# A change to a kernel

A Trainium2 kernel in raw Bass. Each change is traced through the code before it is run; then its result is given, and at the end why.

## The inputs

From the reference program:

~~~python
kernel_name = 'mk_hybrid_d1_jaxref_r8_fd46b3'
~~~

The reference program's inputs, by name, type and shape:

~~~text
L0_attn_a_X: float32 [1, 2048, 128]
L0_attn_a_Wq: float32 [4, 128, 128]
L0_attn_a_Wk: float32 [4, 128, 128]
L0_attn_a_Wv: float32 [4, 128, 128]
L0_attn_a_Wg: float32 [4, 128, 128]
L0_attn_a_Wo: float32 [4, 128, 128]
L0_attn_a_W1: float32 [4, 128, 256]
L0_attn_a_W2: float32 [4, 256, 128]
L0_attn_a_ln_scale: float32 [128]
L0_attn_a_ln_bias: float32 [128]
L0_attn_a_gn_scale: float32 [4, 128]
L0_attn_a_gn_bias: float32 [4, 128]
L0_attn_b_conv_w: float32 [128, 1, 4]
L0_attn_b_conv_b: float32 [128]
L0_attn_b_qk_w: float32 [256, 128]
L0_attn_b_v_w: float32 [256, 128]
L0_attn_b_g_w: float32 [256, 128]
L0_attn_b_g_b: float32 [256]
L0_attn_b_o_w: float32 [128, 256]
L0_attn_b_ln_g: float32 [128]
L0_attn_b_ln_b: float32 [128]
L0_attn_b_freqs: float32 [16, 16]
L0_attn_b_gamma: float32 [16, 1, 1]
L0_ffn_gate_w: float32 [8, 128]
L0_ffn_shared_gate: float32 [256, 128]
L0_ffn_shared_up: float32 [256, 128]
L0_ffn_shared_down: float32 [128, 256]
L0_ffn_r_gate: float32 [8, 256, 128]
L0_ffn_r_up: float32 [8, 256, 128]
L0_ffn_r_down: float32 [8, 128, 256]
~~~

## The kernel

This version passes the check below. Parts that the changes do not touch are left out, as marked.

~~~python
from contextlib import ExitStack
import numpy as np
import concourse.bass as bass
from concourse import mybir
ALU = mybir.AluOpType
ACT = mybir.ActivationFunctionType
AX = mybir.AxisListType
F32 = mybir.dt.float32
I32 = mybir.dt.int32
P = 128
T = 2048
NCH = T // P
D = 128
LAYERS, HEADS, DH, FA = 4, 8, 16, 256
QUARTER = HEADS // 2
GROUPS = NCH // 2
STEPS = LAYERS * GROUPS
EPS = 1e-5
RING = 4
# ... lines 20 to 30 left out
    earlier = (np.arange(P)[:, None] < np.arange(P)[None, :]).astype(np.float32)
# ... lines 32 to 35 left out
def retention_tables():
    gam = (np.float32(1.0) - np.exp(np.linspace(np.log(1 / 32), np.log(1 / 64), HEADS))
           .astype(np.float32)).astype(np.float64)
    inv = (np.float32(1.0) / np.power(np.float32(10000.0), np.arange(0, DH, 2, dtype=np.float32)
                                      / np.float32(DH))).astype(np.float32)
# ... lines 41 to 45 left out
    ct = np.zeros((T, 2, HEADS, DH // 2, 2))
    st = np.zeros((T, 2, HEADS, DH // 2, 2))
# ... lines 48 to 53 left out
    head = np.arange(D) // DH
# ... lines 55 to 59 left out
    eye = np.eye(P, dtype=np.float32)
    small = np.concatenate([eye, causal, block, hm, dec, routing_tables()], 1).astype(np.float32)
    return rot, np.ascontiguousarray(small)
def wait(eng, sem, value):
    if isinstance(value, int) and value <= 0:
        return
    eng.wait_ge(sem, value)
# ... lines 67 to 70 left out
def build(nc, a, outs):
    ctx = ExitStack()
    with ctx:
# ... lines 74 to 81 left out
        eye, causal, block = small[:, 0:P], small[:, P:2 * P], small[:, 2 * P:3 * P]
        headmask = small[:, 3 * P:3 * P + QUARTER]
        decay = small[:, 3 * P + QUARTER:3 * P + QUARTER + NCH]
        banks = ctx.enter_context(nc.psum_tensor("banks", [P, 8, 512], F32))
        at = 3 * P + QUARTER + NCH
        route = {}
        for name, n in (("earlier", P), ("ones", P), ("rev", EXPERTS), ("tile_no", TILES),
                        ("restart", EXPERTS * NCH)):
            route[name] = small[:, at:at + n]
            at += n
        ffn_w = {
            "gate": sb("gate_sb", [P, EXPERTS]),
# ... lines 94 to 104 left out
        retention(nc, a, xin, resid, stats, (eye, causal, block, headmask, decay), small, banks,
# ... lines 106 to 108 left out
        ow = {"qk": sb("qk_sb", [P, 256]), "v": sb("v_sb", [P, 2, P]), "g": sb("g_sb", [P, 2, P]),
# ... lines 110 to 112 left out
        with ExitStack() as scratch:
            tables = OscillatorTables(nc, a, tabs, ow, sem, scratch)
            ffn(nc, 0, xin, stats, ffn_w, rows_in, rows_back, token_ids, eye, route, banks, loaded_ffn,
                ffn_sems, tables, None)
        oscillator(nc, a, xin, stats, eye, banks, ow, tabs, ffn_sems)
        ffn(nc, 1, xin, stats, ffn_w, rows_in, rows_back, token_ids, eye, route, banks, loaded_ffn,
            ffn_sems, None, outs)
def rsqrt_steps(eng, v, y, tmp, chain, count, done, out):
    n = count + 1
    eng.tensor_scalar(y.bitcast(I32), v.bitcast(I32), -0.5, SEED, ALU.mult, ALU.add).then_inc(chain, 1)
# ... lines 123 to 144 left out
    eng.scalar_tensor_tensor(out=out, in0=tmp, scalar=5 * STEP_SCALE ** 4, in1=y, op0=ALU.add,
# ... lines 146 to 150 left out
def retention(nc, a, xin, resid, out_stats, consts, small, banks, loaded_x, loaded_small, ffn_w, rows_in,
              token_ids, loaded_ffn):
    eye, causal, block, headmask, decay = consts
    ctx = ExitStack()
    with ctx:
# ... lines 156 to 159 left out
        wqkvg = sb("wqkvg", [P, LAYERS, 4, D])
        wo = sb("wo", [P, LAYERS, D])
        w1 = sb("w1", [P, LAYERS, FA])
        w2 = sb("w2", [P, LAYERS, 2, D])
        rot = sb("rot", [P, 2, NCH, 256])
        lnsb = sb("lnsb", [P, 2])
        gn = sb("gn", [P, 2, LAYERS])
        stats = sb("stats", [P, 4, 6])
        mv = sb("mv", [P, 20, 2])
# ... lines 169 to 179 left out
        xzT = sb("xzT", [P, 4, P])
        cosq = sb("cosq", [P, 2, 256])
        sinq = sb("sinq", [P, 2, 256])
        qk = sb("qk", [P, RING, 2, 2, D])
        qkT = sb("qkT", [P, RING, 2, 2, P])
        qexp = sb("qexp", [P, 2, 2, QUARTER, P])
        ve = sb("ve", [P, RING, 2, 4, 2, 2, DH])
        th = sb("th", [P, RING, 2 * P])
        gate = sb("gate", [P, GROUPS, 2 * P])
# ... lines 189 to 191 left out
        yT = sb("yT", [P, 2, P])
        yc = sb("yc", [P, RING, 2, D])
        sq = sb("sq", [P, 2, D])
        ynT = sb("ynT", [P, 2 * P])
        gyT = sb("gyT", [P, 2, P])
        hT = sb("hT", [P, 2, 2 * P])
        vmean = sb("vmean", [P, LAYERS, HEADS])
        zero_rows = sb("zero_rows", [P, TILES, ROW])
        b_qk, b_vg = banks[:, 0, :], banks[:, 1, :]
        b_att = banks[:, 2:4, :].rearrange("p b (h n) -> p (b h) n", n=P)
        b_y, b_sum, b_xz, b_t = banks[:, 4, :], banks[:, 5, :], banks[:, 6, :], banks[:, 7, :]
        s = {n: sem(n) for n in (
            "loaded_early_x", "loaded_early_rot", "loaded_first", "loaded_w", "loaded_ids", "zeroed", "halved",
            "start_chain", "start_rs", "resid_init",
            "qk_ready", "vg_ready", "qkt_ready", "att_ready", "kv_ready", "y_ready", "ytok_ready",
            "gyt_ready", "wo_ready", "xzt_ready", "w1_ready", "w2_ready",
            "v_mean", "v_centred",
            "qkT_sb", "qexp_act", "att_raw", "yT_sb", "yc_sb", "sq_ready", "ynT_sb", "xzT_sb", "v_sb",
            "hT_sb",
            "rot_sum", "att_masked_rest",
            "rot_ready", "gate_ready", "att_masked", "kv_taken", "state_ready",
            "var_ready", "bn_stats_done", "bn_aggr_done", "rs_chain", "rs_ready", "xz_ready",
            "yn_ready", "gy_ready", "yr_ready", "x_next", "joined")}
# ... lines 215 to 217 left out
        def pair(t, g):
            p2 = (g & (GROUPS - 1)) * 2
            return t[:, bass.ds(p2, 2), :]
        def layer(g):
            return (g >> 3) & (LAYERS - 1)
        LAG = 7
        def run(step):
            def go(eng):
                for t in range(STEPS + LAG):
                    step(t, t % RING, lambda n: 0 <= t - n < STEPS)
            return go
        with nc.Block() as blk:
            @blk.sync
            def _(sp):
                x_by_chunk = a["X"].rearrange("b (c p) d -> p (b c) d", p=P)
                sp.dma_start(xin[:, 0:EARLY], x_by_chunk[:, 0:EARLY]).then_inc(s["loaded_early_x"], 16)
                sp.dma_start(small[:], a["small"]).then_inc(loaded_small, 16)
                for n, name in enumerate(("Wq", "Wk", "Wv", "Wg")):
                    sp.dma_start(wqkvg[:, 0, n, :], a[name][0]).then_inc(s["loaded_first"], 16)
                for at in range(EARLY, NCH, 4):
                    sp.dma_start(rot[:, :, at:at + 4], a["rot"][:, :, at:at + 4]).then_inc(s["loaded_w"], 16)
                for n, name in enumerate(("Wq", "Wk", "Wv", "Wg")):
                    sp.dma_start(wqkvg[:, 1:, n, :], a[name][1:].rearrange("l c d -> c l d")) \
                      .then_inc(s["loaded_w"], 16)
                sp.dma_start(wo[:], a["Wo"].rearrange("l c d -> c l d")).then_inc(s["loaded_w"], 16)
                sp.dma_start(w1[:], a["W1"].rearrange("l c f -> c l f")).then_inc(s["loaded_w"], 16)
                sp.dma_start(w2[:], a["W2"].rearrange("l (f c) d -> c l f d", c=P)).then_inc(s["loaded_w"], 16)
                sp.dma_start(ffn_w["gate"][:], a["gateT"]).then_inc(loaded_ffn, 16)
# ... lines 246 to 254 left out
            def _(act):
                act.dma_start(lnsb[:, 0:1], a["ln_scale"].rearrange("(c o) -> c o", o=1)) \
                   .then_inc(s["loaded_first"], 16)
                act.dma_start(lnsb[:, 1:2], a["ln_bias"].rearrange("(c o) -> c o", o=1)) \
                   .then_inc(s["loaded_first"], 16)
                act.dma_start(xin[:, EARLY:], a["X"].rearrange("b (c p) d -> p (b c) d", p=P)[:, EARLY:]) \
                   .then_inc(loaded_x, 16)
                act.dma_start(rot[:, :, 0:EARLY], a["rot"][:, :, 0:EARLY]).then_inc(s["loaded_early_rot"], 16)
                for n, name in enumerate(("gn_scale", "gn_bias")):
                    act.dma_start(gn[:, n], a[name]).then_inc(s["loaded_w"], 16)
                act.wait_ge(s["loaded_first"], 16 * N_FIRST)
                def raw_scores(g, c):
                    wait(act, s["y_ready"], 2 * g + c - 1)
                    wait(act, s["att_ready"], 2 * g + c + 1)
# ... lines 269 to 283 stand in the diff
                        wait(act, s["gyt_ready"], g + 1)
                        wait(act, s["gy_ready"], g)
                        act.activation(ynT[:], b_xz[:, 0:256], ACT.Identity,
                                       scale=gn[:, 0, layer(g):layer(g) + 1],
                                       bias=gn[:, 1, layer(g):layer(g) + 1]).then_inc(s["ynT_sb"], 1)
                    if on(2):
                        g, v = t - 2, (u - 2) % RING
                        wait(act, s["qkt_ready"], g + 1)
# ... lines 292 to 299 stand in the diff
                        wait(act, s["att_ready"], 2 * g - 2)
                        for hd in range(QUARTER):
# ... lines 302 to 325 stand in the diff
                        for c in range(2):
                            src = b_vg[:, c * P:c * P + P].rearrange("p (q j d) -> p q j d", q=4, j=2)
                            dst = ve[:, v, c].rearrange("p q e j d -> p q (e j) d")[:, :, 0:4:3, :]
                            act.activation(dst, src, ACT.Copy)
# ... lines 330 to 341 stand in the diff
                pool.memset(ve[:], 0.0).then_inc(s["zeroed"], 1)
                pool.memset(state[:], 0.0).then_inc(s["zeroed"], 1)
                pool.memset(zero_rows[:, :, 0:D], 0.0).then_inc(s["zeroed"], 1)
                pool.wait_ge(loaded_small, 16)
                def masked(g, c):
                    wait(pool, s["att_raw"], 2 * g + c + 1)
                    pool.tensor_tensor(att[:, c, HALF:HEADS], att[:, c, HALF:HEADS],
                                       spread(causal.unsqueeze(1), 1, HALF), ALU.mult) \
                        .then_inc(s["att_masked_rest"], 1)
                def step(t, u, on):
                    if t == 4:
                        pool.wait_ge(s["loaded_ids"], 16)
# ... lines 354 to 361 stand in the diff
                    if on(1):
                        g, v = t - 1, (u - 1) % RING
                        wait(pool, s["rot_ready"], g + 1)
                        wait(pool, s["kv_ready"], g - 3)
                        wait(pool, s["qkt_ready"], g - 3)
                        pool.tensor_tensor(qk[:, v].rearrange("p a b c -> p (a b c)"),
                                           cosq[:].rearrange("p a b -> p (a b)"),
# ... lines 369 to 375 stand in the diff
                pe.wait_ge(s["loaded_first"], 16 * N_FIRST)
                pe.wait_ge(loaded_small, 16)
                pe.wait_ge(s["zeroed"], 2)
                def scores(g, v, c):
                    wait(pe, s["qexp_act"], g + 1)
                    wait(pe, s["att_raw"], 2 * g + c)
                    wait(pe, s["att_masked"], 2 * g + c)
                    for hh in range(2):
                        rows = slice(64 * hh, 64 * hh + 64)
                        ins = pe.matmul(b_att[:, 4 * hh:4 * hh + 4, :], qkT[rows, v, 1, c],
                                        qexp[rows, v % 2, c], start=True, stop=True)
                    ins.then_inc(s["att_ready"], 1)
                def outputs(g, v, c):
                    wait(pe, s["state_ready"], 2 * g + c)
                    if c == 0:
                        wait(pe, s["yc_sb"], g)
                    wait(pe, s["att_masked_rest"], 2 * g + c + 1)
                    wait(pe, s["att_masked"], 2 * g + c + 1)
                    out = b_y[:, c * P:c * P + P]
                    pe.matmul(out, state[:, c], qkT[:, v, 0, c], start=True, stop=False,
                              skip_group_check=True)
                    for e in range(2):
                        for q in range(4):
                            ins = pe.matmul(out[32 * q:32 * q + 32, :],
                                            ve[:, v, c, q, e].rearrange("p j d -> p (j d)"),
                                            att[:, c, 2 * q + e, :], start=False, stop=(e == 1),
# ... lines 402 to 455 stand in the diff
                            wait(pe, s["ynT_sb"], t - 4)
                        wait(pe, s["xz_ready"], t + 1)
                        for n in range(lo, hi):
                            ins = pe.transpose(b_xz[:, n * P:n * P + P], xz[:, n], eye)
# ... lines 460 to 466 stand in the diff
                                            wo[:, layer(g), :], start=True, stop=True)
                        ins.then_inc(s["wo_ready"], 1)
                    if on(3):
                        wait(pe, s["yT_sb"], t - 2)
# ... lines 471 to 478 stand in the diff
                            pe.matmul(b_vg[:, c * P:c * P + P], xzT[:, c], wqkvg[:, layer(t), 2, :],
# ... lines 480 to 505 stand in the diff
                dve.memset(mv[:], 1.0).then_inc(s["start_chain"], 1)
                dve.memset(vv[:], 1.0).then_inc(s["start_chain"], 1)
                dve.wait_ge(s["start_chain"], 2)
                def input_statistics(part, lo, hi, links):
                    for c in range(lo, hi):
# ... lines 511 to 513 left out
                    for c in range(lo, hi):
# ... lines 515 to 517 left out
                    dve.tensor_scalar(v0[:, lo:hi], mv0[:, lo:hi, 1], EPS, None, ALU.add) \
                       .then_inc(s["start_chain"], 1)
                    dve.wait_ge(s["start_chain"], links + 3)
                    rsqrt(dve, v0[:, lo:hi], y0[:, lo:hi], t0[:, lo:hi], s["start_chain"], links + 3,
                          s["start_rs"], rs0[:, lo:hi])
                def normalise_input(part, lo, hi):
                    dve.wait_ge(s["start_rs"], part + 1)
                    for c in range(lo, hi):
# ... lines 526 to 529 left out
                def centre_values(part, lo, hi):
                    wv = wqkvg[:, lo:hi, 2, :].rearrange("p l (a d) -> p l a d", d=DH)
                    mean = vmean[:, lo:hi]
                    dve.tensor_reduce(mean, wv, AX.X, ALU.add).then_inc(s["v_mean"], 1)
                    dve.wait_ge(s["v_mean"], part + 1)
                    for l in range(lo, hi):
                        ins = dve.scalar_tensor_tensor(
                            out=wqkvg[:, l, 2, :].rearrange("p (a d) -> p a d", d=DH),
                            in0=spread(vmean[:, l].unsqueeze(2), 2, DH), scalar=-1.0 / DH,
                            in1=wqkvg[:, l, 2, :].rearrange("p (a d) -> p a d", d=DH),
                            op0=ALU.mult, op1=ALU.add)
# ... lines 541 to 547 left out
                def masked(g, c):
                    wait(dve, s["y_ready"], 2 * g + c - 1)
                    wait(dve, s["att_ready"], 2 * g + c + 1)
                    dve.tensor_tensor(att[:, c, 0:HALF], b_att[:, 0:HALF],
                                      spread(causal.unsqueeze(1), 1, HALF), ALU.mult).then_inc(s["att_masked"], 1)
                def chunk_decay(g, c):
                    return decay[:, bass.ds((g & (GROUPS - 1)) * 2 + c, 1)]
                def keys_values(g, c):
                    wait(dve, s["state_ready"], 2 * g + c - 1)
                    wait(dve, s["kv_ready"], g + 1)
                    dve.scalar_tensor_tensor(out=kvm[:, c], in0=b_t[:, c * P:c * P + P],
                                             scalar=chunk_decay(g, c), in1=block,
                                             op0=ALU.mult, op1=ALU.mult).then_inc(s["kv_taken"], 1)
                def new_state(g, c):
                    wait(dve, s["kv_taken"], 2 * g + c + 1)
                    wait(dve, s["state_ready"], 2 * g + c)
                    wait(dve, s["y_ready"], 2 * g + c)
                    dve.scalar_tensor_tensor(out=state[:, 1 - c], in0=state[:, c],
                                             scalar=chunk_decay(g, c), in1=kvm[:, c],
                                             op0=ALU.mult, op1=ALU.add).then_inc(s["state_ready"], 1)
                def gates(g, v):
                    wait(dve, s["v_sb"], g + 1)
                    dve.scalar_tensor_tensor(
                        out=gate[:, g % GROUPS], in0=th[:, v], scalar=1.0, in1=b_vg[:, 256:512],
                        op0=ALU.add, op1=ALU.mult).then_inc(s["gate_ready"], 1)
                def mlp_added(g):
                    wait(dve, s["w2_ready"], g + 1)
                    x0 = pair(resid, g)
                    dve.tensor_tensor(x0, b_sum[:, 0:256].rearrange("p (c d) -> p c d", c=2), x0,
                                      ALU.add).then_inc(s["x_next"], 1)
                def rotate_cos(g):
                    wait(dve, s["rot_sum"], g)
                    wait(dve, s["qk_ready"], g + 1)
                    p2 = (g & (GROUPS - 1)) * 2
                    dve.tensor_tensor(cosq[:], b_qk.rearrange("p (c n) -> p c n", c=2),
                                      rot[:, 0, bass.ds(p2, 2), :], ALU.mult)
                def rotate_sin(g):
                    p2 = (g & (GROUPS - 1)) * 2
                    other = b_qk.rearrange("p (n e) -> p n e", e=2)[:, :, ::-1]
                    dve.tensor_tensor(
                        sinq[:].rearrange("p c (n e) -> p (c n) e", e=2), other,
                        rot[:, 1].rearrange("p c (n e) -> p (c n) e", e=2)[:, bass.ds(p2 * P, 256), :],
                        ALU.mult).then_inc(s["rot_ready"], 1)
                def step(t, u, on):
# ... lines 592 to 598 left out
                        dve.wait_ge(s["loaded_w"], 16 * N_W)
                        centre_values(1, 1, LAYERS)
                    lo, hi = (0 if on(0) else 2), (4 if on(6) else 2)
                    if on(6):
                        g = t - 6
                        x2 = pair(resid, g)
# ... lines 605 to 612 stand in the diff
                            ins = dve.bn_stats(stats[:, c], resid[:, bass.ds((t & 7) * 2 + c, 1), :])
                    if on(6):
                        wait(dve, s["yr_ready"], t - 5)
                        for c in range(2):
                            ins = dve.bn_stats(stats[:, 2 + c],
# ... lines 618 to 632 stand in the diff
                    if on(4):
                        wait(dve, s["var_ready"], t - 3)
                    dve.tensor_scalar(vv[:], mv[:, :, 1], EPS, None, ALU.add).then_inc(s["rs_chain"], 1)
# ... lines 636 to 646 stand in the diff
                    next(newton)
                    if on(3):
                        keys_values(t - 3, 1)
# ... lines 650 to 660 stand in the diff
                        for n in range(lo, hi):
                            g = t if n < 2 else t - 6
                            ins = dve.tensor_scalar(xz[:, n], resid[:, bass.ds((g & 7) * 2 + n % 2, 1), :],
# ... lines 664 to 685 stand in the diff
                            p2 = slice(2 * g, 2 * g + 2)
                            dve.tensor_tensor(xin[:, p2], xin[:, p2], resid[:, p2], ALU.add) \
                               .then_inc(s["joined"], 1)
                            dve.wait_ge(s["joined"], g + 1)
                            for c in range(2 * g, 2 * g + 2):
                                dve.bn_stats(out_stats[:, c], xin[:, c])
                run(step)(dve)
def ffn_semaphores(nc, ctx):
# ... lines 694 to 700 left out
    ring = {n: [ctx.enter_context(nc.semaphore(f"ffn_{n}{r}")) for r in range(RING)]
# ... lines 702 to 710 left out
def ffn(nc, call, x, stats, w, rows_in, rows_back, token_ids, eye, route, banks, loaded_ffn, sems, tables,
# ... lines 712 to 714 left out
    with ctx:
        def sb(name, shape, dt=F32):
            return ctx.enter_context(nc.sbuf_tensor(f"ffn{call}_{name}", shape, dt))
        mv = sb("mv", [P, NCH, 2])
# ... lines 719 to 743 left out
        hr = sb("hr", [P, RING, FE])
        yt = sb("yt", [P, RING, D])
# ... lines 746 to 749 left out
        stored_before = call * 16 * TILES // RING
        def run(step):
            def go(eng):
                for t in range(TILES + LAG):
                    step(t, t % RING, t // RING, lambda lag: 0 <= t - lag < TILES)
            return go
        with nc.Block() as blk:
            @blk.sync
            def _(sp):
# ... lines 759 to 761 left out
                def step(t, u, k, on):
                    if on(0):
                        v = t % XT_RING
                        if t >= XT_RING:
                            sp.wait_ge(stored[u], stored_before + (t - XT_RING) // RING * 16 + 16)
# ... lines 767 to 770 left out
                for r in range(RING):
                    sp.wait_ge(stored[r], stored_before + 16 * TILES // RING)
# ... lines 773 to 784 left out
            def _(pool):
# ... lines 786 to 795 left out
                for j in range(TILES):
                    pool.wait_ge(s["yt_ready"], j + 1)
                    token = xt[:, j % XT_RING, D:ROW].bitcast(mybir.dt.uint32)
                    pool.indirect_dma_start(
                        rows_back, bass.IndirectOffsetOnAxis(ap=token, axis=0),
                        yt[:, j % RING], None).then_inc(stored[j % RING], 16)
            @blk.scalar
            def _(act):
                for b in range(NCH // 4):
                    act.wait_ge(s["xnT_psum"], b + 1)
                    act.activation(xnT[:, 4 * b:4 * b + 4].rearrange("p a b -> p (a b)"), banks[:, b, :],
                                   ACT.Copy).then_inc(s["xnT_ready"], 1)
                act.wait_ge(s["top_ready"], 1)
                act.activation(score[:], top_logit[:], ACT.Tanh, scale=0.5).then_inc(s["score_tanh"], 1)
# ... lines 810 to 816 left out
                def weights(t):
                    e = act.value_load(expert_of[0:1, t:t + 1], min_val=0, max_val=EXPERTS - 1)
                    wait(act, s["y_psum"], t - WT_RING + 1)
                    act.activation(wt[:, t % WT_RING, 0:ACT_COLS], w["routed"][:, bass.ds(e, 1), 0:ACT_COLS],
                                   ACT.Copy).then_inc(s["wt_ready"], 1)
                for t in range(AHEAD):
                    weights(t)
                def step(t, u, k, on):
                    if on(0):
# ... lines 826 to 828 left out
                        act.activation(xtT[:, v], banks[:, v, 0:P], ACT.Copy).then_inc(s["xtT_ready"], 1)
# ... lines 830 to 841 left out
            def _(pe):
                pe.wait_ge(loaded_ffn, 16 * LOADS)
                def transposes(b):
                    for c in range(4 * b, 4 * b + 4):
                        pe.wait_ge(s["xn_ready"], c + 1)
                        ins = pe.transpose(banks[:, b, (c % 4) * P:(c % 4) * P + P], xn[:, c], eye)
                    ins.then_inc(s["xnT_psum"], 1)
                def logits(b):
                    pe.wait_ge(s["xnT_ready"], b + 1)
                    for c in range(4 * b, 4 * b + 4):
                        ins = pe.matmul(banks[:, 4, c * EXPERTS:(c + 1) * EXPERTS], xnT[:, c], w["gate"][:],
# ... lines 853 to 893 left out
                def step(t, u, k, on):
                    if on(0):
# ... lines 896 to 898 left out
                        pe.transpose(banks[:, v, 0:P], xt[:, t % XT_RING, 0:D], eye).then_inc(s["xt_psum"], 1)
# ... lines 900 to 910 left out
                    if on(3):
# ... lines 912 to 914 left out
                        for f in range(2):
                            ins = pe.matmul(banks[:, 4 + v, 0:P], hr[:, j % RING, f * P:f * P + P],
# ... lines 917 to 921 left out
            def _(dve):
                for c in range(NCH):
                    ins = dve.bn_aggr(mv[:, c], stats[:, c])
                ins.then_inc(s["aggr_done"], 1)
                dve.wait_ge(s["aggr_done"], 1)
                dve.tensor_scalar(var[:], mv[:, :, 1], EPS, None, ALU.add).then_inc(s["rs_chain"], 1)
# ... lines 928 to 930 left out
                for c in range(NCH):
                    dve.tensor_scalar(xn[:, c], x[:, c], mv[:, c, 0:1], rs[:, c:c + 1],
# ... lines 933 to 943 left out
                dve.tensor_reduce(top_logit[:], logits, AX.X, ALU.max).then_inc(s["top_ready"], 1)
# ... lines 945 to 957 left out
                def shared_add(b):
                    dve.wait_ge(s["shared_ready"], b + 1)
                    part = x[:, BLK * b:BLK * b + BLK]
                    dve.tensor_tensor(part, part, banks[:, 6, :].rearrange("p (c d) -> p c d", c=BLK),
                                      ALU.add).then_inc(s["shared_added"], 1)
# ... lines 963 to 1013 left out
                def step(t, u, k, on):
                    if on(1):
                        j, v = t - 1, (u + 1) % 2
                        wait(dve, s["silr_ready"], j + 1)
                        wait(dve, s["y_psum"], j - RING + 1)
                        dve.tensor_tensor(hr[:, j % RING], silr[:, v], banks[:, 2 + v, FE:2 * FE], ALU.mult) \
                           .then_inc(s["hr_ready"], 1)
                    if on(3):
                        j, v, r = t - 3, (u + 1) % 2, (u - 3) % RING
                        wait(dve, s["y_psum"], j + 1)
                        wait(dve, stored[r], stored_before + j // RING * 16)
# ... lines 1025 to 1031 left out
                for b in range(NCH // BLK):
                    part = slice(BLK * b, BLK * b + BLK)
                    dve.wait_ge(gathered[b], 16)
                    dve.tensor_tensor(x[:, part], x[:, part], yg[:, part], ALU.add).then_inc(s["added"], 1)
# ... lines 1036 to 1039 left out
def oscillator(nc, a, x, stats, eye, banks, w, tabs, ffn_sems):
# ... lines 1041 to 1045 left out
    with ctx:
# ... lines 1047 to 1049 left out
        mv = sb("mv", [P, NCH, 2])
# ... lines 1051 to 1055 left out
        sq = sb("sq", [P, 4, 256])
# ... lines 1057 to 1069 left out
        on = sb("on", [P, 2, 4, D])
# ... lines 1071 to 1078 left out
        def affine(eng, b):
# ... lines 1080 to 1083 left out
            eng.tensor_tensor(on[:, b % 2], on[:, b % 2], row("ln_b"), ALU.add).then_inc(s["affine"], 1)
        with nc.Block() as blk:
# ... lines 1086 to 1114 left out
            def _(act):
# ... lines 1116 to 1121 left out
                def convolved(b):
                    act.wait_ge(s["conv_ready"], b + 1)
                    act.activation(xc[:, W * b:W * b + W], banks[:, 0, :], ACT.Identity,
                                   bias=w["conv_b"][:, 0:1]).then_inc(s["xc_ready"], 1)
                def squares(b):
                    raw = banks[:, 2:4, :].rearrange("p a b -> p (a b)")
                    act.wait_ge(s["qk_ready"], b + 1)
                    wait(act, s["ss_ready"], b)
                    act.activation(sq[:].rearrange("p a b -> p (a b)"), raw, ACT.Square) \
                       .then_inc(s["sq_ready"], 1)
# ... lines 1132 to 1134 left out
                def gate(b):
                    act.wait_ge(s["g_ready"], b + 1)
                    wait(act, s["m_ready"], b)
                    for f in range(HALF):
                        ins = act.activation(th[:, f], banks[:, 6 + f, :], ACT.Tanh, scale=0.5,
                                             bias=w["g_b"][:, f:f + 1])
# ... lines 1141 to 1162 left out
            def _(pe):
# ... lines 1164 to 1178 left out
                def queries_keys(b):
                    pe.wait_ge(s["xc_ready"], b + 1)
                    if b == 1:
                        pe.wait_ge(s["sq_ready"], 1)
# ... lines 1183 to 1189 left out
                    ins.then_inc(s["qk_ready"], 1)
                def gates(b):
                    wait(pe, s["th_ready"], b)
                    if b == 0:
                        pe.wait_ge(s["xT_ready"], NB)
                    for f in range(HALF):
                        ins = pe.matmul(banks[:, 6 + f, :], w["g"][:, f], xc[:, W * b:W * b + W],
                                        start=True, stop=True)
                    ins.then_inc(s["g_ready"], 1)
# ... lines 1199 to 1204 left out
                def by_channel(b):
                    pe.wait_ge(s["qn_ready"], b + 1)
                    pe.wait_ge(s["sq_ready"], min(b + 2, NB))
# ... lines 1208 to 1250 left out
            def _(dve):
# ... lines 1252 to 1255 left out
                dve.tensor_scalar(var[:], mv[:, :, 1], EPS, None, ALU.add).then_inc(s["rs_chain"], 1)
# ... lines 1257 to 1263 left out
                def gated(b):
# ... lines 1265 to 1267 left out
                    dve.scalar_tensor_tensor(out=m[:], in0=th[:], scalar=1.0, in1=banks[:, 4:6, :],
                                             op0=ALU.add, op1=ALU.mult).then_inc(s["m_ready"], 1)
# ... lines 1270 to 1273 left out
                def summed(b, f):
# ... lines 1275 to 1277 left out
                    dve.tensor_tensor_scan(mem[:, b % 2, f], one[:], m[:, f], first, ALU.mult,
                                           ALU.add).then_inc(s["mem_chain"], 1)
# ... lines 1280 to 1285 left out
                def normalise(b):
                    dve.wait_ge(s["sq_ready"], b + 1)
                    dve.tensor_reduce(ss[:], sq[:].rearrange("p c (a d) -> p (c a) d", d=DH), AX.X,
                                      ALU.add).then_inc(s["ss_ready"], 1)
# ... lines 1290 to 1293 left out
                    newton = rsqrt_steps(dve, ss[:], sy[:], st[:], s["q_chain"], at + 1, s["q_rs"], srs[:])
# ... lines 1295 to 1312 left out
                def norm_out(b, between):
# ... lines 1314 to 1323 left out
                    dve.tensor_scalar(ov[:], omv[:, :, 1], EPS, None, ALU.add).then_inc(s["o_chain"], 1)
# ... lines 1325 to 1335 left out
                def add_out(b):
                    dve.wait_ge(s["affine"], 2 * b + 2)
                    part = x[:, 4 * b:4 * b + 4]
                    dve.tensor_tensor(part, part, on[:, b % 2], ALU.add).then_inc(s["out_ready"], 1)
# ... lines 1340 to 1357 left out
class OscillatorTables:
# ... lines 1359 to 1375 left out
    def load(self, sp):
# ... lines 1377 to 1387 left out
        for f in range(2):
            sp.dma_start(self.rows[0][8 * f:8 * f + 8, :], self.dec[0:P:DH, f, :]).then_inc(self.rows_out, 16)
# ... lines 1390 to 1392 left out
    def load_inverse(self, sp):
# ... lines 1394 to 1397 left out
        for f in range(2):
            for h in range(8):
                sp.dma_start(self.rdec[DH * h:DH * h + DH, f, :],
                             self.rows[1][8 * f + h, :].partition_broadcast(DH)).then_inc(self.spread_in, 16)
# ... lines 1402 to 1452 left out
    def inverse(self, dve):
        flat = self.flat
        dve.wait_ge(self.flat_in, 16)
        dve.tensor_scalar(flat[:], flat[:], 2.0, 1e-6, ALU.mult, ALU.add).then_inc(self.inverted, 1)
        dve.wait_ge(self.inverted, 1)
        dve.reciprocal(flat[:], flat[:]).then_inc(self.inverted, 1)
    def sine(self, act):
        act.wait_ge(self.angles, 1)
        act.wait_ge(self.quarter_set, 1)
        act.activation(self.cos[:], self.cos[:], ACT.Sin, bias=self.quarter[:, 0:1]).then_inc(self.done, 1)
# ... lines 1463 to 1500 left out
~~~

## The check

Each version is built for the chip and then run in the instruction-level simulator with its race detector on. The run must end, and the outputs must be finite and agree with the reference within bounds. A version can fail by a data race, a semaphore race, a deadlock, NaN or inf, wrong values, a read of memory that it has not written, or a refusal by the build. The simulator fills memory that was never written with NaN and refuses most reads of bytes that still belong to an earlier tile.

## Change 1, to the kernel above

~~~diff
--- before.py
+++ after.py
@@ -269,15 +269,19 @@
                     act.activation(att[:, c, HALF:HEADS], b_att[:, HALF:HEADS], ACT.Copy) \
                        .then_inc(s["att_raw"], 1)
                 def step(t, u, on):
+                    if on(3):
+                        raw_scores(t - 3, 1)
                     if on(4):
                         g, v = t - 4, (u - 4) % RING
-                        wait(act, s["gyt_ready"], g - 3)
-                        wait(act, s["ytok_ready"], g + 1)
-                        act.activation(yc[:, v].rearrange("p a b -> p (a b)"), b_y[:, 0:256], ACT.Copy) \
-                           .then_inc(s["yc_sb"], 1)
                         wait(act, s["yc_sb"], g + 1)
                         wait(act, s["var_ready"], g)
                         act.activation(sq[:], yc[:, v], ACT.Square, scale=DH ** -0.5).then_inc(s["sq_ready"], 1)
+                    if on(7):
+                        g = t - 7
+                        wait(act, s["w1_ready"], g + 1)
+                        wait(act, s["w2_ready"], g)
+                        act.activation(hT[:].rearrange("p a b -> p (a b)"), b_t, ACT.Gelu_apprx_tanh) \
+                           .then_inc(s["hT_sb"], 1)
                     if on(5):
                         g = t - 5
                         wait(act, s["halved"], 1)
@@ -292,8 +296,6 @@
                         wait(act, s["y_ready"], 2 * g - 6)
                         act.activation(qkT[:, v].rearrange("p a b c -> p (a b c)"), b_t, ACT.Copy) \
                            .then_inc(s["qkT_sb"], 1)
-                    if on(3):
-                        raw_scores(t - 3, 1)
                     if on(2):
                         g, v = t - 2, (u - 2) % RING
                         wait(act, s["qkT_sb"], g + 1)
@@ -302,24 +304,8 @@
                             ins = act.activation(qexp[:, v % 2, :, hd, :], qkT[:, v, 0], ACT.Copy,
                                                  scale=headmask[:, hd:hd + 1])
                         ins.then_inc(s["qexp_act"], 1)
-                    if on(3):
-                        g = t - 3
-                        wait(act, s["y_ready"], 2 * g + 2)
-                        wait(act, s["ytok_ready"], g)
-                        act.activation(yT[:].rearrange("p a b -> p (a b)"), b_y[:, 0:256], ACT.Copy) \
-                           .then_inc(s["yT_sb"], 1)
-                    lo, hi = (0 if on(0) else 2), (4 if on(6) else 2)
-                    if hi > lo:
-                        wait(act, s["xzt_ready"], t + 1)
-                        if on(7):
-                            wait(act, s["w1_ready"], t - 6)
-                        if on(1):
-                            wait(act, s["qk_ready"], t)
-                        act.activation(xzT[:, lo:hi].rearrange("p a b -> p (a b)"),
-                                       b_xz[:, lo * P:hi * P], ACT.Identity,
-                                       scale=lnsb[:, 0:1], bias=lnsb[:, 1:2]).then_inc(s["xzT_sb"], 1)
-                    if on(0):
-                        g, v = t, u
+                    if on(1):
+                        g, v = t - 1, (u - 1) % RING
                         wait(act, s["vg_ready"], g + 1)
                         wait(act, s["y_ready"], 2 * g - 6)
                         wait(act, s["gate_ready"], g - 3)
@@ -330,12 +316,28 @@
                         act.activation(th[:, v], b_vg[:, 256:512], ACT.Tanh, scale=0.5).then_inc(s["v_sb"], 1)
                     if on(2):
                         raw_scores(t - 2, 0)
-                    if on(6):
-                        g = t - 6
-                        wait(act, s["w1_ready"], g + 1)
-                        wait(act, s["w2_ready"], g)
-                        act.activation(hT[:].rearrange("p a b -> p (a b)"), b_t, ACT.Gelu_apprx_tanh) \
-                           .then_inc(s["hT_sb"], 1)
+                    if on(3):
+                        g = t - 3
+                        wait(act, s["y_ready"], 2 * g + 2)
+                        wait(act, s["ytok_ready"], g)
+                        act.activation(yT[:].rearrange("p a b -> p (a b)"), b_y[:, 0:256], ACT.Copy) \
+                           .then_inc(s["yT_sb"], 1)
+                    lo, hi = (0 if on(0) else 2), (4 if on(6) else 2)
+                    if hi > lo:
+                        wait(act, s["xzt_ready"], t + 1)
+                        if on(1):
+                            wait(act, s["vg_ready"], t)
+                        elif on(7):
+                            wait(act, s["w1_ready"], t - 6)
+                        act.activation(xzT[:, lo:hi].rearrange("p a b -> p (a b)"),
+                                       b_xz[:, lo * P:hi * P], ACT.Identity,
+                                       scale=lnsb[:, 0:1], bias=lnsb[:, 1:2]).then_inc(s["xzT_sb"], 1)
+                    if on(3):
+                        g, v = t - 3, (u - 3) % RING
+                        wait(act, s["gyt_ready"], g - 3)
+                        wait(act, s["ytok_ready"], g + 1)
+                        act.activation(yc[:, v].rearrange("p a b -> p (a b)"), b_y[:, 0:256], ACT.Copy) \
+                           .then_inc(s["yc_sb"], 1)
                 run(step)(act)
             @blk.gpsimd
             def _(pool):
@@ -354,8 +356,6 @@
                         pool.tensor_copy(zero_rows[:, :, D:ROW].bitcast(I32),
                                          token_ids[:, NCH:].unsqueeze(2)) \
                             .then_inc(s["zeroed"], 1)
-                    if on(3):
-                        masked(t - 3, 1)
                     if t == 2:
                         pool.wait_ge(s["loaded_w"], 16 * N_W)
                         pool.tensor_scalar(gn[:], gn[:], 0.5, None, ALU.mult).then_inc(s["halved"], 1)
@@ -369,7 +369,9 @@
                                            sinq[:].rearrange("p a b -> p (a b)"), ALU.add) \
                             .then_inc(s["rot_sum"], 1)
                     if on(2):
-                        masked(t - 2, 0)
+                        masked(t - 2, 1)
+                    if on(1):
+                        masked(t - 1, 0)
                 run(step)(pool)
             @blk.tensor
             def _(pe):
@@ -402,54 +404,8 @@
                                             skip_group_check=True)
                     ins.then_inc(s["y_ready"], 1)
                 def step(t, u, on):
-                    w = (u - 3) % RING
-                    if t == 5:
+                    if t == 4:
                         pe.wait_ge(s["loaded_w"], 16 * N_W)
-                    if on(5):
-                        g, v = t - 5, (u - 5) % RING
-                        wait(pe, s["xzT_sb"], t)
-                        wait(pe, s["yn_ready"], g + 1)
-                        for c in range(2):
-                            ins = pe.transpose(b_xz[:, c * P:c * P + P], yc[:, v, c], eye)
-                        ins.then_inc(s["gyt_ready"], 1)
-                    if on(2):
-                        g, v = t - 2, (u - 2) % RING
-                        if on(7):
-                            wait(pe, s["hT_sb"], t - 6)
-                        elif on(4):
-                            wait(pe, s["kv_taken"], 2 * t - 6)
-                        elif on(3):
-                            wait(pe, s["qkT_sb"], t - 2)
-                        wait(pe, s["rot_sum"], g + 1)
-                        for n in range(4):
-                            ins = pe.transpose(b_t[:, n * P:n * P + P], qk[:, v, n % 2, n // 2], eye)
-                        ins.then_inc(s["qkt_ready"], 1)
-                    if on(7):
-                        g = t - 7
-                        wait(pe, s["yr_ready"], min(t - 5, STEPS))
-                        wait(pe, s["hT_sb"], g + 1)
-                        for c in range(2):
-                            for f in range(2):
-                                ins = pe.matmul(b_sum[:, c * P:c * P + P], hT[:, f, c * P:c * P + P],
-                                                w2[:, layer(g), f, :], start=(f == 0), stop=(f == 1))
-                        ins.then_inc(s["w2_ready"], 1)
-                    if on(3):
-                        scores(t - 3, w, 1)
-                    if on(3):
-                        g = t - 3
-                        wait(pe, s["v_sb"], g + 1)
-                        wait(pe, s["qkT_sb"], min(t - 1, STEPS))
-                        if on(7) and not on(2):
-                            wait(pe, s["hT_sb"], t - 6)
-                        for c in range(2):
-                            plain = ve[:, w, c].rearrange("p q e j d -> p q (e j) d")[:, :, 0:4:3, :]
-                            ins = pe.matmul(b_t[:, c * P:c * P + P], qk[:, w, c, 1], plain,
-                                            start=True, stop=True)
-                        ins.then_inc(s["kv_ready"], 1)
-                    if on(3):
-                        outputs(t - 3, w, 0)
-                    if on(3):
-                        outputs(t - 3, w, 1)
                     lo, hi = (0 if on(0) else 2), (4 if on(6) else 2)
                     if hi > lo:
                         if on(5):
@@ -460,7 +416,10 @@
                         ins.then_inc(s["xzt_ready"], 1)
                     if on(5):
                         g = t - 5
-                        wait(pe, s["x_next"], t - 6)
+                        if on(7):
+                            wait(pe, s["x_next"], t - 6)
+                        else:
+                            wait(pe, s["yr_ready"], g)
                         wait(pe, s["gy_ready"], g + 1)
                         for c in range(2):
                             ins = pe.matmul(b_sum[:, c * P:c * P + P], gyT[:, c],
@@ -471,8 +430,72 @@
                         for c in range(2):
                             ins = pe.transpose(b_y[:, c * P:c * P + P], yT[:, c], eye)
                         ins.then_inc(s["ytok_ready"], 1)
+                    if on(2):
+                        scores(t - 2, (u - 2) % RING, 1)
+                    if on(6):
+                        g = t - 6
+                        if on(3):
+                            wait(pe, s["kv_taken"], 2 * (t - 2))
+                        else:
+                            wait(pe, s["hT_sb"], g)
+                        wait(pe, s["xzT_sb"], t + 1)
+                        for f in range(2):
+                            ins = pe.matmul(b_t[:, 256 * f:256 * f + 256],
+                                            w1[:, layer(g), f * P:f * P + P], xzT[:, 2:4],
+                                            start=True, stop=True)
+                        ins.then_inc(s["w1_ready"], 1)
+                    if on(4):
+                        g, v = t - 4, (u - 4) % RING
+                        if not on(6):
+                            wait(pe, s["xzT_sb"], t + 1)
+                        wait(pe, s["yn_ready"], g + 1)
+                        for c in range(2):
+                            ins = pe.transpose(b_xz[:, c * P:c * P + P], yc[:, v, c], eye)
+                        ins.then_inc(s["gyt_ready"], 1)
                     if on(0):
-                        wait(pe, s["xzT_sb"], t + 1)
+                        if not on(4):
+                            wait(pe, s["xzT_sb"], t + 1)
+                        wait(pe, s["rot_ready"], t)
+                        for c in range(2):
+                            ins = pe.matmul(b_qk[:, 256 * c:256 * c + 256], xzT[:, c],
+                                            wqkvg[:, layer(t), 0:2, :], start=True, stop=True)
+                        ins.then_inc(s["qk_ready"], 1)
+                    if on(1):
+                        g, v = t - 1, (u - 1) % RING
+                        if on(6):
+                            wait(pe, s["hT_sb"], t - 5)
+                        elif on(3):
+                            wait(pe, s["kv_taken"], 2 * (t - 2))
+                        else:
+                            wait(pe, s["qkT_sb"], g)
+                        wait(pe, s["rot_sum"], g + 1)
+                        for n in range(4):
+                            ins = pe.transpose(b_t[:, n * P:n * P + P], qk[:, v, n % 2, n // 2], eye)
+                        ins.then_inc(s["qkt_ready"], 1)
+                    if on(6):
+                        g = t - 6
+                        if on(5):
+                            wait(pe, s["yr_ready"], t - 4)
+                        else:
+                            wait(pe, s["x_next"], g)
+                        if not on(1):
+                            wait(pe, s["hT_sb"], g + 1)
+                        for c in range(2):
+                            for f in range(2):
+                                ins = pe.matmul(b_sum[:, c * P:c * P + P], hT[:, f, c * P:c * P + P],
+                                                w2[:, layer(g), f, :], start=(f == 0), stop=(f == 1))
+                        ins.then_inc(s["w2_ready"], 1)
+                    if on(2):
+                        g, v = t - 2, (u - 2) % RING
+                        if on(1):
+                            wait(pe, s["qkT_sb"], t)
+                        wait(pe, s["v_sb"], g + 1)
+                        for c in range(2):
+                            plain = ve[:, v, c].rearrange("p q e j d -> p q (e j) d")[:, :, 0:4:3, :]
+                            ins = pe.matmul(b_t[:, c * P:c * P + P], qk[:, v, c, 1], plain,
+                                            start=True, stop=True)
+                        ins.then_inc(s["kv_ready"], 1)
+                    if on(0):
                         wait(pe, s["v_centred"], 2 if t >= GROUPS // 2 else 1)
                         wait(pe, s["gate_ready"], t)
                         for c in range(2):
@@ -480,26 +503,12 @@
                                       start=True, stop=True)
                         pe.matmul(b_vg[:, 256:512], wqkvg[:, layer(t), 3, :], xzT[:, 0:2],
                                   start=True, stop=True).then_inc(s["vg_ready"], 1)
-                    if on(6):
-                        if on(3):
-                            wait(pe, s["kv_taken"], 2 * t - 4)
-                        elif on(2):
-                            wait(pe, s["qkT_sb"], min(t - 1, STEPS))
-                        wait(pe, s["xzT_sb"], t + 1)
-                        for f in range(2):
-                            ins = pe.matmul(b_t[:, 256 * f:256 * f + 256],
-                                            w1[:, layer(t - 6), f * P:f * P + P], xzT[:, 2:4],
-                                            start=True, stop=True)
-                        ins.then_inc(s["w1_ready"], 1)
                     if on(2):
-                        scores(t - 2, (u - 2) % RING, 0)
-                    if on(0):
-                        wait(pe, s["rot_ready"], t)
-                        wait(pe, s["xzT_sb"], t + 1)
-                        for c in range(2):
-                            ins = pe.matmul(b_qk[:, 256 * c:256 * c + 256], xzT[:, c],
-                                            wqkvg[:, layer(t), 0:2, :], start=True, stop=True)
-                        ins.then_inc(s["qk_ready"], 1)
+                        outputs(t - 2, (u - 2) % RING, 0)
+                    if on(1):
+                        scores(t - 1, (u - 1) % RING, 0)
+                    if on(2):
+                        outputs(t - 2, (u - 2) % RING, 1)
                 run(step)(pe)
             @blk.vector
             def _(dve):
@@ -605,8 +614,6 @@
                         wait(dve, s["wo_ready"], g + 1)
                         dve.tensor_tensor(x2, b_sum[:, 0:256].rearrange("p (c d) -> p c d", c=2), x2,
                                           ALU.add).then_inc(s["yr_ready"], 1)
-                    if on(3):
-                        masked(t - 3, 0)
                     if on(0):
                         wait(dve, s["x_next"], t - 7)
                         for c in range(2):
@@ -618,15 +625,19 @@
                                                resid[:, bass.ds(((t - 6) & 7) * 2 + c, 1), :])
                     if hi > lo:
                         ins.then_inc(s["bn_stats_done"], 1)
-                    if on(4):
-                        wait(dve, s["sq_ready"], t - 3)
-                        dve.tensor_reduce(mv[:, 4:20, 1], sq[:].rearrange("p c (a d) -> p (c a) d", d=DH),
-                                          AX.X, ALU.add).then_inc(s["var_ready"], 1)
+                    if on(3):
+                        masked(t - 3, 1)
                     if hi > lo:
                         wait(dve, s["bn_stats_done"], t + 1)
                         for n in range(lo, hi):
                             ins = dve.bn_aggr(mv[:, n], stats[:, n])
                         ins.then_inc(s["bn_aggr_done"], 1)
+                    if on(4):
+                        wait(dve, s["sq_ready"], t - 3)
+                        dve.tensor_reduce(mv[:, 4:20, 1], sq[:].rearrange("p c (a d) -> p (c a) d", d=DH),
+                                          AX.X, ALU.add).then_inc(s["var_ready"], 1)
+                    if on(2):
+                        gates(t - 2, (u - 2) % RING)
                     chain = RS_LINKS + 1
                     if hi > lo:
                         wait(dve, s["bn_aggr_done"], t + 1)
@@ -636,11 +647,18 @@
                     dve.wait_ge(s["rs_chain"], chain * t + 1)
                     newton = rsqrt_steps(dve, vv[:], vy[:], vt[:], s["rs_chain"], chain * t + 1,
                                          s["rs_ready"], rs[:])
-                    if on(7):
-                        mlp_added(t - 7)
                     next(newton)
-                    if on(1):
-                        gates(t - 1, (u - 1) % RING)
+                    next(newton)
+                    next(newton)
+                    if on(4):
+                        new_state(t - 4, 1)
+                    next(newton)
+                    if on(5):
+                        g = t - 5
+                        wait(dve, s["ynT_sb"], g + 1)
+                        wait(dve, s["wo_ready"], g)
+                        dve.tensor_tensor(gyT[:].rearrange("p a b -> p (a b)"), ynT[:], gate[:, g % GROUPS],
+                                          ALU.mult).then_inc(s["gy_ready"], 1)
                     next(newton)
                     if on(3):
                         keys_values(t - 3, 0)
@@ -650,11 +668,10 @@
                     next(newton)
                     if on(3):
                         new_state(t - 3, 0)
-                    next(newton)
-                    if on(3):
-                        masked(t - 3, 1)
                     for _ in newton:
                         pass
+                    if on(1):
+                        rotate_cos(t - 1)
                     dve.wait_ge(s["rs_ready"], t + 1)
                     if hi > lo:
                         wait(dve, s["xzt_ready"], t)
@@ -664,22 +681,16 @@
                                                     mv[:, n, 0:1], rs[:, n:n + 1],
                                                     ALU.subtract, ALU.mult)
                         ins.then_inc(s["xz_ready"], 1)
-                    if on(1):
-                        rotate_cos(t - 1)
+                    if on(7):
+                        mlp_added(t - 7)
+                    if on(2):
+                        masked(t - 2, 0)
                     if on(1):
                         rotate_sin(t - 1)
-                    if on(5):
-                        g = t - 5
-                        wait(dve, s["ynT_sb"], g + 1)
-                        wait(dve, s["wo_ready"], g)
-                        dve.tensor_tensor(gyT[:].rearrange("p a b -> p (a b)"), ynT[:], gate[:, g % GROUPS],
-                                          ALU.mult).then_inc(s["gy_ready"], 1)
                     if on(4):
                         yv = yc[:, (u - 4) % RING].rearrange("p c (a d) -> p (c a) d", d=DH)
                         dve.tensor_tensor(yv, yv, spread(rs[:, 4:20].unsqueeze(2), 2, DH), ALU.mult) \
                            .then_inc(s["yn_ready"], 1)
-                    if on(3):
-                        new_state(t - 3, 1)
                     if isinstance(t, int) and t >= STEPS:
                         for g in ([GROUPS - LAG - 1] if t == STEPS else []) + [GROUPS - LAG + t - STEPS]:
                             dve.wait_ge(s["x_next"], STEPS - GROUPS + g + 1)
~~~

### Trace

1. Hunks in order.
   - ACT: `raw_scores(t-3,1)` goes first. `yc` moves from lag 4 to lag 3, at the step's end. `hT` moves from lag 6 to lag 7. The `ve`/`th` block (`v_sb`) moves from lag 0 to lag 1. `yT` and `xzT` move later, and `xzT` now waits on `vg_ready`, else `w1_ready`.
   - Pool: the masks become (t-2,1), (t-1,0).
   - PE: the order is rebuilt as xz transposes, wo(t-5), ytok(t-3), scores(t-2,1), w1(t-6), gyt(t-4), qk(t), qkt(t-1), w2(t-6), kv(t-2), vg(t), outputs(t-2,0), scores(t-1,0), outputs(t-2,1). `loaded_w` is waited at t=4.
   - DVE: the order is yr(t-6), stats, masked(t-3,1), aggr, var(t-4), gates(t-2), the chain with new_state(t-4,1), gy(t-5), keys_values(t-3), new_state(t-3,0), then cos(t-1), xz, mlp(t-7), masked(t-2,0), sin(t-1), yn(t-4).
   - No shape or allocation changes.

2. Bank 7 (`b_t`) has three users. Is each write behind the last read?
   - At t=10, w1(4) waits `kv_taken` 16. That covers keys_values(7,·), the readers of kv(7) from PE step 9.
   - qkt(9) waits `hT_sb` 5, which is hT(4), in ACT step 11.
   - kv(8) waits `qkT_sb` 10, which is qkT(9), also in ACT step 11.
   - First trips: t=1 needs nothing. At t=2, qkt(1) waits `qkT_sb` 1. At t=3 it waits `kv_taken` 2, covering kv(0) from PE step 2.
   - Tail (STEPS=32): at t=33 there is no qkt, but w2(27) waits `hT_sb` 28 before kv(31). At t=34, w1(28) waits `kv_taken` 64. From t=35 it waits `hT_sb` g. Every case is ordered.

3. Bank 5 (`b_sum`) alternates wo and w2.
   - At t=10, wo(5) waits `x_next` 4, which is mlp(3), the reader of w2(3) from PE step 9.
   - w2(4) then waits `yr_ready` 6, which is yr(5), the reader of wo(5), at the start of DVE step 11.
   - mlp(4) follows in DVE step 11.
   - t=5 finds the bank free. At t=6, wo(1) waits `yr_ready` 1 and w2(0) waits 2.
   - At t=37 there is no wo, so w2(31) waits `x_next` 31, covering w2(30). The alternation holds.

4. Bank 6 (`b_xz`).
   - At step t the xz transposes wait `ynT_sb` t-4, covering gyt(t-5) from PE step t-1.
   - gyt(t-4) comes after `xzT_sb` t+1, waited by w1, or directly when `not on(6)`.
   - qk(t) relies on that same wait when `on(4)`, and otherwise waits itself.
   - At t=37, `ynT_sb` 32 was already waited at t=36. `xzT_sb` gets one increment for each t from 0 to 37, so the absolute counts agree.

5. `xzT` overwritten too early? Its readers at step t are w1(t-6), qk(t) and vg(t), with vg last. ACT step t+1 waits `vg_ready` t+1. The Trainium skill's TensorE page says matmuls complete in program order, so this covers qk and w1 too. At t=33 and later the wait becomes `w1_ready` t-6, covering w1(t-7).

6. Bank 1 (`b_vg`) and the gates.
   - vg(t) waits `gate_ready` t, that is gates(t-1), now in DVE step t+1. gates(t-1) waits `v_sb` t, produced in ACT step t, so both readers precede the write.
   - Could PE step t waiting on DVE step t+1 form a cycle? Before gates(t-1), DVE step t+1 needs `wo_ready` t-4 (wo(t-5), early in PE step t), scores(t-2,1) (early in PE step t), and sq(t-3) from ACT step t+1.
   - sq(t-3) needs yc(t-3), which needs ytok(t-3), also early in PE step t. None of these lies after vg(t), so there is no cycle.

7. Bank 4 (`b_y`). The chain is outputs(t-3) in PE step t-1, yT(t-3) in ACT step t, ytok(t-3) in PE step t, yc(t-3) at the end of ACT step t. Then outputs(t-2,0) waits `yc_sb` t-2. The ring slot of `yc` waits `gyt_ready` g-3, so the old transpose is finished. sq(t-4) waits `yc_sb` t-3, and yn(t-4) follows var, which waited on sq.

8. Scores, masks and `att`.
   - PE issues (0,0) at t=1, then (0,1), (1,0) at t=2. ACT raw, DVE mask and Pool mask follow that (g,c) order, so the counts 2g+c+1 mean the same item everywhere.
   - scores(t-2,1) needs masked(t-2,0), late in DVE step t. DVE up to there needs only PE step t-1: `w2_ready` t-6, `kv_ready` t-2, `qk_ready` t, `att_ready` 2t-3.
   - scores(t-1,0) needs qexp(t-1) from ACT step t+1. ACT reaches it through hT(t-6) (w1 in PE step t), ynT(t-4) (gyt in PE step t) and qkT(t-1) (qkt in PE step t), all earlier in PE step t.
   - outputs(t-2,1) needs Pool's (t-2,1), fed by the first ACT item of step t+1. No cycle appears.

9. State.
   - outputs(t-2,0) needs `state_ready` 2(t-2), which is new_state(t-3,1) in DVE step t+1. It waits `y_ready` 2(t-3)+1, already met.
   - outputs(t-2,1) needs new_state(t-2,0), which waits `y_ready` 2(t-2) and `kv_taken`. kv(t-2) comes earlier in PE step t.
   - keys_values(g,1) waits `state_ready` 2g, the reader of the old `kvm[:,1]`, and new_state(g-1,1) now precedes it in the same DVE step. The order is sound.

10. Start at t=1. PE runs xzt(1), qk(1) with `rot_ready` 1, qkt(0) with `rot_sum` 1, and vg(1) waiting on gates(0) in DVE step 2. It then runs scores(0,0), waiting on qexp(0) in ACT step 2. ACT step 1 needs `vg_ready` 1 and `xzt_ready` 2. DVE step 2 reaches gates(0) without needing scores(0,0). The pipeline starts.

11. `rotate_cos` is now apart from `rotate_sin`. `cosq` has no increment of its own. The skill calls the VectorE queue strict FIFO, with the pipe drained between ops, and `rot_ready` sits on the later op. `rot_sum` g protects the old `cosq` and `sinq`. qk(t) waits `rot_ready` t, so `b_qk` is read by both first.

12. The end. The join at DVE step 32 waits `x_next` 26, and mlp(25) in that step gives 26. At t=38 it waits 32, given by mlp(31). hT(31) sits in ACT step 38 and w2(31) in PE step 37. The range STEPS+7 holds both.

13. `next(newton)`. The printed lines show seven explicit calls, where the old code has five, the left-out stretch between `keys_values` calls holding one. Too few yields would raise at build. The body of `rsqrt_steps` is left out, so this stays open. A seed, two or more refinement rounds and a final product over some 22 hidden lines leave room for seven.

14. Weights. `wo` is first read at t=5, `w1` at t=6 and layer 1 at t=8, all after the t=4 wait. `gn` is guarded by `halved`.

15. Weighing: all banks, rings and counts traced close. The riskiest new access is vg(t) over `b_vg` with gates delayed to lag 2, closed by `wait(pe, s["gate_ready"], t)`. The remaining doubt is the unseen yield count. The forecast is that the version passes.

Verdict before the run: it passes the check (chance of passing: 85 in 100).

### Result

The version passed the check. It also gave the right result on a Trainium2 chip.

## Why change 1 passed

A near version failed with a data race:

~~~text
PsumBankConflict: PSUM bank conflict (core 0): PE WRITE(banks) and the earlier DVE READ(banks) both use PSUM bank 5, partitions 0-31, and nothing orders them: the earlier instruction is DVE instruction #1265 and engine PE is only synchronized with DVE instructions through #1264.
Prior Instruction I-6676 : DVE TensorTensor wait:S[w2_ready]>=31 out=[dt.float32@resid_set+1536:[[2048, 128], [1, 256]]] in=[dt.float32@banks_set+2560:[[4096, 128], [1, 256]], dt.float32@resid_set+1536:[[2048, 128], [1, 256]]] op=AluOpType.add  update:S[x_next]++1
[cut]
~~~

From that version to this one:

~~~diff
--- before.py
+++ after.py
@@ -475,5 +475,8 @@
                     if on(6):
                         g = t - 6
-                        wait(pe, s["yr_ready"], min(t - 4, STEPS))
+                        if on(5):
+                            wait(pe, s["yr_ready"], t - 4)
+                        else:
+                            wait(pe, s["x_next"], g)
                         if not on(1):
                             wait(pe, s["hT_sb"], g + 1)
~~~

PSUM bank 5 (`b_sum`) holds both the wo and the w2 products. While wo still runs, two orders alternate: w2(t-6) waits `yr_ready` t-4, so yr has read wo(t-5); wo(t-5) itself waited `x_next` t-6, so mlp(t-7) has read w2(t-7).

At t=37 `on(5)` is false because wo ended with item 31 at t=36. The previous writer of bank 5 is then w2(30), whose reader is mlp(30). The version that passes takes the `else` branch: `wait(pe, s["x_next"], g)` with g=31, which is mlp(30)'s increment.

The near version waits `yr_ready` min(33, 32) = 32. That is yr(31), which precedes mlp(30) in DVE step 37. Its message names a DVE TensorTensor with `wait:S[w2_ready]>=31`, updating `x_next` and reading bank 5. Its output is at resid offset 1536 = 6·2·128, group 30&7 = 6, so it is mlp(30). The message cuts off PE's instruction, but the likely one is the w2(31) matmul. PE was synchronised through #1264 only, and the reader is #1265.

The rule that the wait must cover the bank's latest reader comes from the message and from the PSUM page's bank-collision section. The chip run reported for this version was right; the near version on a chip is not run.

The trace in hindsight. The forecast was right. Step 3 decided it: it found w2(31) at t=37 waiting `x_next` 31, exactly where the near version fails. Step 15 ranked vg over `b_vg` as riskiest instead, though step 3 had closed the tail.

Step 13 is false in "the left-out stretch between `keys_values` calls holding one": that call is printed, as `next(newton)` before `keys_values(t-3, 1)`. The totals recount to seven new and five old. Its guess that `rsqrt_steps` yields at least seven times rested on left-out lines; the pass settles that doubt. The other counts recomputed agree, among them `kv_taken` 16 at t=10, `kv_taken` 64 at t=34, and `x_next` 26 and 32 in the join.

To carry over. When a pipelined reorder lets two products share one PSUM bank, recheck the tail steps where one producer has stopped: the waits that PE has passed by then, directly or through a chain, must cover the reader of the bank's last write (here, at t=37, the other product's previous item), and a clamped count of the stopped one may not do so by itself.
